# A change to a kernel

A Trainium2 kernel in raw Bass for eight cores. Each change is traced through the code before it is run; then its result is given, and at the end why.

## The inputs

From the reference program:

~~~python
kernel_name = 'mk_decoder_postln_d2_seqx_r8_bf7d46'
~~~

The reference program's inputs, by name, type and shape, before any split over the cores:

~~~text
x: float32 [32, 128, 128]
ctx_1024: float32 [32, 128, 128]
fside_BxSx4_0: float32 [32, 128, 4]
L0_attn_Wq: float32 [128, 128]
L0_attn_bq: float32 [128]
L0_attn_Wk: float32 [32, 128]
L0_attn_bk: float32 [32]
L0_attn_Wv: float32 [32, 128]
L0_attn_bv: float32 [32]
L0_attn_Wo: float32 [128, 128]
L0_attn_bo: float32 [128]
L0_xattn_Wq: float32 [128, 1024]
L0_xattn_Wk: float32 [128, 1024]
L0_xattn_Wv: float32 [128, 1024]
L0_xattn_Wo: float32 [1024, 128]
L0_ffn_switch_w: float32 [128, 8]
L0_ffn_switch_b: float32 [8]
L0_ffn_w1: float32 [8, 128, 512]
L0_ffn_b1: float32 [8, 512]
L0_ffn_w2: float32 [8, 512, 128]
L0_ffn_b2: float32 [8, 128]
L1_attn_w_qkv: float32 [3072, 128]
L1_attn_w_out: float32 [128, 1024]
L1_attn_b_out: float32 [128]
L1_xattn_Wq: float32 [1024, 128]
L1_xattn_bq: float32 [1024]
L1_xattn_Wk: float32 [1024, 128]
L1_xattn_bk: float32 [1024]
L1_xattn_Wv: float32 [1024, 128]
L1_xattn_bv: float32 [1024]
L1_xattn_Wo: float32 [128, 1024]
L1_xattn_bo: float32 [128]
L1_xattn_Wg: float32 [16, 8]
L1_xattn_bg: float32 [16]
L1_ffn_router_w: float32 [128, 8]
L1_ffn_router_b: float32 [8]
L1_ffn_w1: float32 [8, 128, 512]
L1_ffn_b1: float32 [8, 512]
L1_ffn_w2: float32 [8, 512, 128]
L1_ffn_b2: float32 [8, 128]
~~~

## The kernel

This version passes the check below. Parts that the changes do not touch are left out, as marked.

~~~python
from contextlib import ExitStack
import numpy as np
import concourse.bass as bass
from concourse import mybir
F32 = mybir.dt.float32
BF16 = mybir.dt.bfloat16
I32 = mybir.dt.int32
NO_SIGN = 0x7FFFFFFF
ALU = mybir.AluOpType
ACT = mybir.ActivationFunctionType
AX = mybir.AxisListType
NCORES = 8
NB = 32 // NCORES
S = 128
D = 128
H = 16
G = 4
HG = H // G
E = 8
F = 512
FC = F // 128
HB = 2
HALVES = NB // HB
TB = HB * S
EPS = 1e-5
CLIP = 1e-6
NEG = -1e30
TWO_PI_HI = 6.28125
TWO_PI_LO = 2 * np.pi - 6.28125
MAGIC = 1.5 * 2.0 ** 23
ANGLE_MAX = 3.1415925
PREPARE_AT, INVERT_AT = (4, 0), (4, 3)
DISTANCE_AT, FLOOR_AT, LOG_AT = ((5, 0), (6, 0)), ((5, 1), (6, 1)), (6, 3)
DIFFERENCE_AT = ((8, 1), (8, 2))
ANGLE_AT = (((8, 3), (9, 0), (9, 1)), ((9, 2), (9, 3), (10, 0)))
BOUND_AT, SINE_AT = ((10, 1), (10, 2)), (11, 3)
SCHEDULE = (
    (("rope", -1),),
    (("rope", 0),),
    (("rope", 1),),
    (("rope", 2),),
    (("rope", 3), ("cross0", -1)),
    (("rope", 4), ("cross0", 0), ("geometry", 4)),
    (("rope", 5), ("cross0", 1), ("geometry", 5)),
    (("rope", 6), ("cross0", 2), ("geometry", 6)),
    (("cross0", 3), ("experts0", -1)),
    (("experts0", 0), ("cross0", 4), ("geometry", 8)),
    (("cross0", 5), ("experts0", 1), ("levels", -2), ("geometry", 9)),
    (("experts0", 2), ("levels", -1), ("cross1", -3), ("geometry", 10)),
    (("experts0", 3), ("geometry", 11), ("levels", 0)),
    (("levels", 1), ("cross1", -2)),
    (("levels", 2),),
    (("levels", 3), ("cross1", -1)),
    (("cross1", 0), ("levels", 4)),
    (("cross1", 1),),
    (("cross1", 2),),
    (("cross1", 3), ("experts1", -1)),
    (("experts1", 0), ("cross1", 4)),
    (("cross1", 5), ("experts1", 1)),
    (("experts1", 2),),
    (("experts1", 3),),
)
class Core:
    def __init__(self, nc, stack, dram):
        self.nc, self.stack, self.dram = nc, stack, dram
        self.sems = {}
        self.freed = {}
        self.started = self.sem("constants_set")
        self.stored = self.sem("outputs_stored")
        self.bank = [stack.enter_context(nc.psum_tensor(f"bank{i}", [128, 512], F32)) for i in range(8)]
        self.x_all = self.sb("x_all", [128, NB * D])
        self.xT_all = self.sb("xT_all", [128, NB * S])
        self.cT_all = self.sb("cT_all", [128, NB * S])
        self.logits_all = self.sb("logits_all", [128, NB * E])
        self.ident = self.sb("ident", [128, 128])
        self.half_power = self.sb("half_power", [128, HB])
        self.eps_tile = self.sb("eps_tile", [128, HB])
        self.zeros = self.sb("zeros", [128, 1])
        self.quarter_turn = self.sb("quarter_turn", [128, 1])
        self.half = self.sb("half", [128, 1])
        self.dve_mark = self.sb("dve_mark", [128, 1])
        self.att_wo = self.sb("att_wo", [128, H * 64 // 128, D])
        self.att_w = [self.sb(f"att_w{n}", [128, H * 64]) for n in "qkv"]
        self.late_mem = self.sb("late_mem", [128, 4 * H * 64])
        self.late_w = [self.late_mem[:, i * H * 64:(i + 1) * H * 64] for i in range(3)]
        self.late_wo = self.late_mem[:, 3 * H * 64:4 * H * 64].rearrange("p (c n) -> p c n", n=D)
        self.qT_mem = self.sb("qT_mem", [128, 2, 8 * 192])
        self.kT_mem = self.sb("kT_mem", [128, 2, 8 * 224])
        self.val_mem = self.sb("val_mem", [128, 2, H * 68])
        self.probs_mem = self.sb("probs_mem", [128, G, HG * S])
        self.ctx_mem = self.sb("ctx_mem", [128, 2, H, 64])
        self.ctxT_mem = self.sb("ctxT_mem", [128, 8, S])
        self.s_x = self.sem("x_loaded")
        self.s_ctx = self.sem("context_loaded")
        self.att_loaded = self.sem("att_weights_loaded")
        self.lev_loaded = self.sem("lev_weights_loaded")
        self.late_loaded = self.sem("late_weights_loaded")
    def sb(self, name, shape, dt=F32, stack=None):
        return (stack or self.stack).enter_context(self.nc.sbuf_tensor(name, shape, dt))
    def sem(self, name):
        if name not in self.sems:
            self.sems[name] = self.nc.alloc_semaphore(name)
        return self.sems[name]
    def wait_apart(self, v, sem, value):
        v.wait_ge(sem, value)
        v.tensor_copy(self.dve_mark[:, :], self.eps_tile[:, 0:1])
    def take_banks(self, rank, **of):
        self.freed[rank] = {int(name[4:]): told for name, told in of.items()}
        return self.freed, rank
def claim(engine, before, *banks):
    freed, rank = before
    for bank in banks:
        users = [r for r in range(rank) if bank in freed.get(r, ())]
        if users:
            engine.wait_ge(*freed[users[-1]][bank])
def broadcast_rows(ap, n):
    return bass.AP(tensor=ap.tensor, offset=ap.offset, ap=[[0, n]] + [list(p) for p in ap.ap])
class Geometry:
    NJ = 8
    PB = NB // 2
    K = 64
    W = NJ * S
    ANGLE_STEPS = 5 * PB
    def __init__(self, core, emb):
        NJ, PB, W = self.NJ, self.PB, self.W
        self.core, self.dram, self.emb = core, core.dram, emb
        used = 0
        def part(n):
            nonlocal used
            used += n
            return core.late_mem[:, used - n:used]
        self.pos = part(PB * W)
        BOXES = 2 * PB * (S + NJ)
        self.boxes = part(BOXES)
        used -= BOXES
        self.lo, self.hi, self.lo_j, self.hi_j = part(PB * S), part(PB * S), part(PB * NJ), part(PB * NJ)
        self.size, self.size_j = part(PB * S), part(PB * NJ)
        self.quarter_turn = core.quarter_turn
        self.sines, self.cosines = self.pos, core.late_mem[:, PB * W:2 * PB * W]
        self.turns = self.cosines[:, (PB - 1) * W:PB * W]
        self.s_in = core.sem("geo_boxes_loaded")
        self.s_pre = core.sem("geo_prepared")
        self.s_inv = core.sem("geo_sizes_inverted")
        self.s_dist = core.sem("geo_distance_step")
        self.s_floor = core.sem("geo_floor_step")
        self.s_log = core.sem("geo_logs_ready")
        self.s_diff = core.sem("geo_difference_ready")
        self.s_ang = core.sem("geo_angle_step")
        self.s_abs = core.sem("geo_abs_ready")
        self.s_feat = core.sem("geo_features_ready")
        self.s_out = core.sem("geo_stored")
    def load(self, sp):
        sp.dma_start(self.boxes, self.dram["boxes_wide"]).then_inc(self.s_in, 16)
    def store(self, sp):
        for trig, t in enumerate((self.sines, self.cosines)):
            sp.wait_ge(self.s_feat, trig + 1)
            sp.dma_start(self.emb[:, trig, :, :].rearrange("q p w -> p q w"),
                         t.rearrange("p (q w) -> p q w", q=self.PB)).then_inc(self.s_out, 16)
    def pair(self, t, q):
        return t[:, q * self.W:(q + 1) * self.W]
    def by_pairs(self, t, q, r0, r1):
        return self.pair(t, q)[r0:r1].rearrange("p (n m) -> p n m", n=self.NJ)
    def grid(self, t, q, r0, r1):
        return t[r0:r1, q * S:(q + 1) * S].rearrange("p (a n) -> p a n", a=1).broadcast_to([r1 - r0, self.NJ, S])
    def columns(self, t, q, r0, r1):
        return t[r0:r1, q * self.NJ:(q + 1) * self.NJ].rearrange("p (n a) -> p n a", a=1)\
            .broadcast_to([r1 - r0, self.NJ, S])
    def gpsimd(self, pool):
        K = self.K
        def prepare():
            lo, hi, lo_j, hi_j = self.lo, self.hi, self.lo_j, self.hi_j
            pool.wait_ge(self.s_in, 16)
            pool.tensor_tensor(self.size, hi, lo, ALU.subtract)
            pool.tensor_tensor(self.size_j, hi_j, lo_j, ALU.subtract).then_inc(self.s_pre, 1)
            pool.wait_ge(self.s_pre, 1)
            pool.tensor_scalar(self.size, self.size, 1.0, 1.0, ALU.mult, ALU.add)
            pool.tensor_scalar(self.size_j, self.size_j, 1.0, 1.0, ALU.mult, ALU.add).then_inc(self.s_pre, 1)
            pool.tensor_tensor(lo[0:K], lo[0:K], hi[0:K], ALU.add)
            pool.tensor_tensor(lo_j[0:K], lo_j[0:K], hi_j[0:K], ALU.add).then_inc(self.s_pre, 1)
            pool.wait_ge(self.s_pre, 3)
            pool.tensor_scalar(lo[0:K], lo[0:K], 0.5, 0.0, ALU.mult, ALU.add)
            pool.tensor_scalar(lo_j[0:K], lo_j[0:K], 0.5, 0.0, ALU.mult, ALU.add).then_inc(self.s_pre, 1)
        def quarter(k, g):
            if (k, g) == PREPARE_AT:
                prepare()
        return quarter
    def vector(self, v):
        K, pos = self.K, self.pos
        def distance(q):
            t = self.by_pairs(pos, q, 0, K)
            v.wait_ge(self.s_pre, 4)
            v.tensor_tensor(t, self.grid(self.lo, q, 0, K), self.columns(self.lo_j, q, 0, K), ALU.subtract)\
                .then_inc(self.s_dist, 1)
            v.wait_ge(self.s_inv, 1)
            v.wait_ge(self.s_dist, 2 * q + 1)
            v.tensor_tensor(t, t, self.grid(self.size, q, 0, K), ALU.mult).then_inc(self.s_dist, 1)
        def floor(q):
            t = self.pair(pos, q)[0:K]
            v.wait_ge(self.s_dist, 2 * q + 2)
            v.tensor_scalar(t.bitcast(I32), t.bitcast(I32), NO_SIGN, None, ALU.bitwise_and).then_inc(self.s_floor, 1)
            v.wait_ge(self.s_floor, 2 * q + 1)
            v.tensor_scalar(t, t, 0.001, None, ALU.max).then_inc(self.s_floor, 1)
        def difference(q):
            v.wait_ge(self.s_log, 1)
            v.tensor_tensor(self.by_pairs(pos, q, K, 128), self.grid(self.lo, q, K, 128),
                            self.columns(self.lo_j, q, K, 128), ALU.subtract).then_inc(self.s_diff, 1)
        def angle(q, part):
            t, m, n = self.pair(pos, q), self.turns, 5 * q
            if part == 0:
                v.wait_ge(self.s_log, 2)
                v.wait_ge(self.s_diff, q + 1)
                v.tensor_scalar(t, t, 100.0, None, ALU.mult).then_inc(self.s_ang, 1)
                v.wait_ge(self.s_ang, n + 1)
                v.tensor_scalar(m, t, float(1 / (2 * np.pi)), MAGIC, ALU.mult, ALU.add).then_inc(self.s_ang, 1)
            elif part == 1:
                v.wait_ge(self.s_ang, n + 2)
                v.tensor_scalar(m, m, MAGIC, None, ALU.subtract).then_inc(self.s_ang, 1)
                v.wait_ge(self.s_ang, n + 3)
                v.scalar_tensor_tensor(out=t, in0=m, scalar=-TWO_PI_HI, in1=t, op0=ALU.mult, op1=ALU.add)\
                    .then_inc(self.s_ang, 1)
            else:
                v.wait_ge(self.s_ang, n + 4)
                v.scalar_tensor_tensor(out=t, in0=m, scalar=-TWO_PI_LO, in1=t, op0=ALU.mult, op1=ALU.add)\
                    .then_inc(self.s_ang, 1)
        def bound(q):
            t = self.pair(pos, q)
            v.wait_ge(self.s_ang, self.ANGLE_STEPS)
            v.tensor_scalar(t, t, ANGLE_MAX, -ANGLE_MAX, ALU.min, ALU.max).then_inc(self.s_abs, 1)
            v.wait_ge(self.s_abs, 2 * q + 1)
            v.tensor_scalar(self.pair(self.cosines, q).bitcast(I32), t.bitcast(I32), NO_SIGN, None, ALU.bitwise_and)\
                .then_inc(self.s_abs, 1)
        def quarter(k, g):
            if (k, g) == INVERT_AT:
                v.wait_ge(self.s_pre, 2)
                v.reciprocal(self.size[0:K], self.size[0:K]).then_inc(self.s_inv, 1)
            for q in range(self.PB):
                if (k, g) == DISTANCE_AT[q]:
                    distance(q)
# ... lines 239 to 247 left out
    def scalar(self, act):
        K = self.K
        def logs():
            act.wait_ge(self.s_pre, 2)
            act.activation(self.lo[K:128], self.size[K:128], ACT.Ln)
            act.activation(self.lo_j[K:128], self.size_j[K:128], ACT.Ln).then_inc(self.s_log, 1)
            act.wait_ge(self.s_floor, 2 * self.PB)
            act.activation(self.pos[0:K], self.pos[0:K], ACT.Ln).then_inc(self.s_log, 1)
        def quarter(k, g):
            if (k, g) == LOG_AT:
                logs()
            elif (k, g) == SINE_AT:
                act.preload_act_table(ACT.Sin)
                act.wait_ge(self.s_abs, 2 * self.PB)
                act.activation(self.sines, self.pos, ACT.Sin).then_inc(self.s_feat, 1)
                act.activation(self.cosines, self.cosines, ACT.Sin, bias=self.quarter_turn[:, :], scale=-1.0)\
                    .then_inc(self.s_feat, 1)
                act.preload_act_table(ACT.Exp)
        return quarter
class Tail:
    def __init__(self, core, st, name, bank, bias=None, router=None, x_ready=None, b0=0, done=0):
        self.core, self.bank, self.bias, self.router, self.x_ready = core, bank, bias, router, x_ready
        self.b0, self.done = b0, done
        self.steps = 3 + (bias is not None)
        sb = lambda n, shape: core.sb(f"{name}{b0}_{n}", shape, stack=st)
# ... lines 273 to 277 left out
        sem = lambda n: core.sem(f"{name}_{n}")
# ... lines 279 to 288 left out
    def before(self, b):
        return self.done + self.steps * (b - self.b0)
    def tokens(self, t, b):
        return t[:, (b % NB) * 128:(b % NB + 1) * 128]
# ... lines 293 to 307 left out
    def rsqrt(self, pool, b):
        pool.wait_ge(self.res_step, self.before(b + 1))
        pool.tensor_tensor(self.vpe[:, :], self.mv[:, 1:2], self.core.eps_tile[:, 0:1], ALU.add)\
            .then_inc(self.eps_added, 1)
        pool.wait_ge(self.eps_added, b + 1)
        pool.tensor_tensor(self.rstd[:, :], self.vpe[:, :], self.core.half_power[:, 0:1], ALU.pow)\
            .then_inc(self.rstd_ready, 1)
    def normalise(self, v, b):
        v.wait_ge(self.rstd_ready, b + 1)
        v.tensor_scalar(self.tokens(self.core.x_all, b), self.res[:, :], self.mv[:, 0:1], self.rstd[:, 0:1],
                        ALU.subtract, ALU.mult).then_inc(self.xn_ready, 1)
    def turn_x(self, pe, b, bank):
        pe.wait_ge(self.xn_ready, b + 1)
        pe.transpose(bank, self.tokens(self.core.x_all, b), self.core.ident[:, :]).then_inc(self.x_turned, 1)
    def move_xT(self, act, b, bank):
        act.wait_ge(self.x_turned, b + 1)
        act.activation(self.tokens(self.core.xT_all, b), bank, ACT.Copy).then_inc(self.x_moved, 1)
    def route(self, pe, b):
        pe.wait_ge(self.x_moved, b + 1)
        pe.matmul(self.bank[:, S:S + E], self.tokens(self.core.xT_all, b), self.router[0], start=True, stop=True)\
            .then_inc(self.logits_ready, 1)
    def move_logits(self, v, b):
        v.wait_ge(self.logits_ready, b + 1)
        lb = b % NB
        v.tensor_tensor(self.core.logits_all[:, lb * E:(lb + 1) * E], self.bank[:, S:S + E], self.router[1],
                        ALU.add).then_inc(self.logits_moved, 1)
    def bank_free(self, pe, b):
        pe.wait_ge(self.x_moved, b + 1)
        pe.wait_ge(self.logits_moved, b + 1)
class Phase:
    def __init__(self, tensor=None, scalar=None, vector=None, gpsimd=None):
        self.tensor, self.scalar, self.vector, self.gpsimd = tensor, scalar, vector, gpsimd
def rope_phase(core, st, scratch):
    dram = core.dram
    HD, VW = 8, 32
    sb = lambda n, shape: core.sb(f"rope_{n}", shape, stack=st)
    sem = lambda n: core.sem(f"rope_{n}")
# ... lines 345 to 387 left out
    X_LOADS = 2
    tail = Tail(core, st, "rope", bank_t, bias[:, :], None, lambda b: (core.s_x, 16 * X_LOADS))
    core.take_banks(0, bank0=(s_shift, G * NB), bank1=(s_shift, G * NB), bank2=(s_pT, G * NB), bank3=(s_raw, NB),
                    bank4=(s_mov[0], 2 * NB), bank5=(s_mov[1], NB), bank6=(s_cTm, NB), bank7=(tail.x_moved, NB))
    FIRST_LOADS = 3
    def load(sp):
        sp.dma_start(core.xT_all[:, :], dram["xT"]).then_inc(s_w, 16)
        sp.dma_start(first[:, :], dram["a0_first"]).then_inc(s_w, 16)
        sp.dma_start(core.ident[:, :], dram["identity"]).then_inc(s_w, 16)
    def load_rest(sp):
        sp.dma_start(core.x_all[:, :], dram["x"]).then_inc(core.s_x, 16)
        sp.dma_start(out_w[:, :], dram["a0_out"]).then_inc(core.s_x, 16)
# ... lines 400 to 442 left out
        def turn_back(b):
            pe.wait_ge(s_raw, b + 1)
            if b > 0:
                pe.wait_ge(s_cTm, b)
            for i in range(HG):
                mm = pe.transpose(bank_b[:, i * S:(i + 1) * S], raw[:, i, :], core.ident[:, :])
            mm.then_inc(s_back, 1)
        def turn_context(b):
            pe.wait_ge(s_norm, b + 1)
            pe.transpose(bank_b[:, 0:S], ctx[:, b % 2, :, :].rearrange("p h d -> p (h d)"),
                         core.ident[:, :]).then_inc(s_cT, 1)
        def project_out(b):
            pe.wait_ge(s_cTm, b + 1)
            if b > 0:
                pe.wait_ge(tail.x_moved, b)
            pe.matmul(bank_t[:, 0:D], ctxT[:, :], wo[:, :], start=True, stop=True).then_inc(tail.out_ready, 1)
        def turn_x(b):
            pe.wait_ge(tail.res_step, tail.before(b) + 1)
            tail.turn_x(pe, b, bank_t[:, 0:S])
        def warm(n):
            zero = kT[:, 1, :, :].rearrange("p g n -> p (g n)").bitcast(BF16)
            for _ in range(n):
                pe.matmul(bank_o[:, :], zero[:, 0:128], zero[:, 0:512], start=True, stop=True)
# ... lines 466 to 505 left out
            def wide(t, a, e):
                return t[:, a:e].rearrange("p (a d) -> p a d", a=1).broadcast_to([128, 20, e - a])
# ... lines 508 to 511 left out
            def by_group(t3):
                return t3.rearrange("p (g i) d -> p g i d", g=G)
# ... lines 514 to 516 left out
        def empty(b, part):
            if part == 0:
                rotate(b)
            if part == 2:
                v.wait_ge(s_prj[1], b + 1)
                v.tensor_copy(val[:, b % 2, :, 0:HD], z[:, 160:192].rearrange("p (h d) -> p h d", d=HD))\
                    .then_inc(s_val, 1)
# ... lines 524 to 578 left out
        def move_probs(b, i):
            act.wait_ge(s_turn, HG * b + i + 1)
            if b > 0:
                act.wait_ge(s_ctx, b)
            act.activation(probsT[:, :, i, :], bank_p[:, :].rearrange("p (g n) -> p g n", g=G), ACT.Copy)\
                .then_inc(s_pT, 1)
# ... lines 585 to 592 left out
        def move_context(b):
            act.wait_ge(s_cT, b + 1)
            act.activation(ctxT[:, :], bank_b[:, 0:S], ACT.Copy).then_inc(s_cTm, 1)
        def move_raw(b):
            act.wait_ge(s_ctx, b + 1)
            if b > 0:
                act.wait_ge(s_back, b)
            act.activation(raw[:, :, :].rearrange("p i n -> p (i n)"), bank_o[:, :], ACT.Copy).then_inc(s_raw, 1)
# ... lines 601 to 623 left out
    def gpsimd(pool):
        def quarter(k, g):
            if g == 2 and 2 <= k < NB + 2:
                tail.rsqrt(pool, k - 2)
        return quarter
# ... lines 629 to 631 left out
def cross_phase(core, st, layer, x_before, xT_before, router, emb=None, scratch=None):
# ... lines 633 to 636 left out
    HD, CH, FILLS = 64, 8, 3
    SCALE = float(HD) ** -0.5
    sb = lambda n, shape, dt=F32: core.sb(f"cross{layer}_{n}", shape, dt, stack=st)
    sem = lambda n: core.sem(f"cross_{n}")
# ... lines 641 to 672 left out
    if boxes:
        KB = 96
# ... lines 675 to 697 left out
    before = core.take_banks(
        1 + 3 * layer, bank0=(s_exp, G * BEND), bank1=(s_exp, G * BEND), bank2=(s_pT, G * BEND),
        bank4=(s_mov[1 if boxes else 0], FILLS * BEND), bank6=(tail.logits_moved, BEND),
        **(dict(bank7=(s_cTm, 2 * BEND), bank5=(s_gated, G * NB), bank3=(s_gated, G * NB)) if boxes
           else dict(bank3=(s_cTm, 2 * BEND), bank5=(s_mov[1], FILLS * BEND))))
    def bank_j(b, k):
        return core.bank[5 if k == 1 and (not boxes or b == B0) else 4]
    def head(g, i):
        return 8 * (g // 2) + 2 * i + g % 2
    def load(sp):
        for t, source in wl:
            sp.dma_start(t, source).then_inc(s_w, 16)
    def load_weights(sp):
        for t, n in zip((wq, wk, wv), "qkv"):
            sp.dma_start(t, dram[f"{w}_w{n}"]).then_inc(w_loaded[0], 16)
        sp.dma_start(wo, dram[w + "_wo"].rearrange("(c p) n -> p c n", p=128)).then_inc(w_loaded[0], 16)
    def load_feats(sp, b):
        par = b % 2
        if b >= 2:
            sp.wait_ge(s_box, 2 * (b - 1))
        for trig in range(2):
            for kind in range(2):
                p, r = 64 * trig + 32 * kind, 64 * kind + 32 * par
                sp.dma_start(feats[p:p + 32, par, :, :].rearrange("p a n -> p (a n)"),
                             emb[b // 2, trig, r:r + 32, :]).then_inc(s_feats[par], 16)
    def tensor(pe):
        def fill(k, b, n):
            if boxes and b > B0 and k == 1:
                pe.wait_ge(s_mov[0], FILLS * b + n + 1)
            elif boxes and b > B0 and (b, n) != (B0 + 1, 0):
                pe.wait_ge(s_mov[1], FILLS * b + n)
            elif b > 0 or n > 0:
                pe.wait_ge(s_mov[k], FILLS * b + n)
# ... lines 731 to 810 left out
        def turn_x(b):
            pe.wait_ge(tail.res_step, tail.before(b) + 1)
            tail.turn_x(pe, b, bank_t[:, 0:S])
        def fold_value_bias():
            pe.wait_ge(s_bias, 1)
            for c in range(CH):
                mm = pe.matmul(bank_t[:, 3 * D:4 * D], bv_wide[:, c, :], wo[:, c, :], start=(c == 0),
                               stop=(c == CH - 1))
            mm.then_inc(s_bias, 1)
# ... lines 820 to 892 left out
        def largest(b, g):
            t = G * b + g
            v.wait_ge(s_scores, t + 1)
            if t >= 2:
                v.wait_ge(s_exp, t - 1)
            v.tensor_reduce(top[:, g % 2, :], bank_s[g % 2][:, :].rearrange("p (h n) -> p h n", h=HG), AX.X, ALU.max,
                            negate=True).then_inc(s_top, 1)
# ... lines 900 to 910 left out
        def move_context(b, half):
            v.wait_ge(s_ctx, 2 * b + half + 1)
            if half == 0 and b > B0:
                v.wait_ge(tail.out_ready, b)
            v.tensor_copy(ctxT[:, 4 * half:4 * half + 4, :].rearrange("p c n -> p (c n)"), bank_o[:, :])\
                .then_inc(s_cTm, 1)
# ... lines 917 to 955 left out
            def normalise_previous():
                if now and g > 0:
                    normalise_probs(b, g - 1)
                elif last and g == 0:
                    normalise_probs(b - 1, 3)
# ... lines 961 to 1007 left out
            h0 = head(g, 0)
            act.activation(probsT[:, h0:h0 + 7:2, :], bank_p[:, :].rearrange("p (h n) -> p h n", h=HG), ACT.Copy)\
                .then_inc(s_pT, 1)
        def exponentials(b, g):
            t = G * b + g
            act.wait_ge(s_top, t + 1)
            if t >= G:
                act.wait_ge(s_turn, t - 3)
            for i in range(HG):
                at, minus_top = bank_s[g % 2][:, i * S:(i + 1) * S], top[:, g % 2, i:i + 1]
                if boxes:
                    ins = act.activation(probs[:, g, i, :], at, ACT.Exp, bias=minus_top)
                else:
                    ins = act.activation(probs[:, g, i, :], at, ACT.Exp, bias=minus_top,
                                         accum_out=sums[:, g, i:i + 1])
            ins.then_inc(s_exp, 1)
        def move_context(b, half):
            act.wait_ge(s_ctx, 2 * b + half + 1)
            if half == 0 and b > B0:
                act.wait_ge(tail.out_ready, b)
            act.activation(ctxT[:, 4 * half:4 * half + 4, :].rearrange("p c n -> p (c n)"), bank_o[:, :],
                           ACT.Copy).then_inc(s_cTm, 1)
        def quarter(k, g):
            b = B0 + k
            now, last, older = 0 <= k < NB, 0 <= k - 1 < NB, k >= 2
            if k <= -2:
                return
            if k == -1:
                if g == 0:
                    act.wait_ge(s_w, 16 * len(wl))
                    if boxes:
                        act.wait_ge(s_bq, 1)
                empty(B0, g)
                if boxes:
                    empty(B0, g, 1)
                return
            if g == 2 and older:
                tail.move_xT(act, b - 2, bank_t[:, 0:S])
            if now and boxes:
                exponentials(b, g)
            if g >= 2 and now:
                move_probs(b, g - 2)
            elif g < 2 and last:
                move_probs(b - 1, g + 2)
            if now and not boxes:
                exponentials(b, g)
            if k + 1 < NB:
                empty(b + 1, g)
            if last and boxes and g % 2 == 0:
                move_context(b - 1, g // 2)
        return quarter
    def gpsimd(pool):
        def quarter(k, g):
            if g == 0 and k >= 2:
                tail.rsqrt(pool, B0 + k - 2)
        return quarter
    phase = Phase(tensor, scalar, vector, gpsimd)
    phase.load, phase.load_weights, phase.load_feats, phase.tail = load, load_weights, load_feats, tail
    phase.projected = [(s, FILLS * BEND) for s in s_prj]
    return phase
class Experts:
    GATE_STEPS, GATE_EXP = (9, 18), (2, 8)
    def __init__(self, core):
        self.core = core
        sb, sem = core.sb, lambda n: core.sem("experts_" + n)
        self.w1 = sb("experts_w1", [128, 2, E, F])
        self.w2 = sb("experts_w2", [128, E, FC, D])
        self.b1 = sb("experts_b1", [128, 2, E, FC])
        self.b2 = sb("experts_b2", [128, E * D])
        self.order = sb("experts_order", [128, E])
        self.hid = sb("experts_hidden", [128, 2, FC, TB])
        self.acc = sb("experts_acc", [128, 2, HB, D])
        self.gates = sb("experts_gates", [128, 2, HB, E])
        self.t_a = sb("experts_t_a", [128, HB, E])
        self.t_b = sb("experts_t_b", [128, HB, E])
        self.t_c = sb("experts_t_c", [128, HB, E])
        self.m_a = sb("experts_m_a", [128, HB])
        self.m_b = sb("experts_m_b", [128, HB])
        self.m_c = sb("experts_m_c", [128, HB])
        self.m_d = sb("experts_m_d", [128, HB])
        self.m_e = sb("experts_m_e", [128, HB])
        self.stats = sb("experts_stats", [128, HB, 6])
        self.mv = sb("experts_mv", [128, HB, 2])
        self.vpe = sb("experts_vpe", [128, HB])
        self.rstd = sb("experts_rstd", [128, HB])
        self.s_small = sem("biases_loaded")
        self.s_w1 = sem("w1_loaded")
        self.s_w2 = sem("w2_loaded")
        self.s_gate = sem("gate_step")
        self.s_gexp = sem("gate_exp")
        self.s_b2 = sem("second_biases_loaded")
        self.s_h = sem("hidden_ready")
        self.s_a = sem("activated")
        self.s_y = sem("y_ready")
        self.s_bias = sem("bias_added")
        self.s_acc = sem("accumulated")
        self.s_norm = sem("norm_step")
        self.s_eps = sem("eps_added")
        self.s_rs = sem("rstd_ready")
        self.s_xn = sem("xn_ready")
    def load_small(self, sp):
        for layer in range(2):
            sp.dma_start(self.b1[:, layer, :, :].rearrange("p e c -> p (e c)"), self.core.dram[f"f{layer}_b1"])\
                .then_inc(self.s_small, 16)
        sp.dma_start(self.order[:, :], broadcast_rows(self.core.dram["order"], 128)).then_inc(self.s_small, 16)
    def load_b2(self, sp, layer):
        if layer > 0:
            sp.wait_ge(self.s_xn, HALVES * layer)
        sp.dma_start(self.b2[:, :], broadcast_rows(self.core.dram[f"f{layer}_b2"].rearrange("e d -> (e d)"), 128))\
            .then_inc(self.s_b2, 16)
    def load_w1(self, sp, layer, pair):
        sp.dma_start(self.w1[:, layer, 2 * pair:2 * pair + 2, :],
                     self.core.dram[f"f{layer}_w1"][2 * pair:2 * pair + 2].rearrange("e p f -> p e f"))\
            .then_inc(self.s_w1, 16)
    def load_w2(self, sp, layer):
        if layer > 0:
            sp.wait_ge(self.s_y, E * HALVES * layer)
        for e in range(E):
            sp.dma_start(self.w2[:, e, :, :],
                         self.core.dram[f"f{layer}_w2"][e].rearrange("(c p) n -> p c n", p=128))\
                .then_inc(self.s_w2, 16)
    def layer(self, layer, tail, tail_batches):
        core = self.core
        top2 = layer == 1
        func = ACT.Relu if top2 else ACT.Gelu_apprx_tanh
        bank_h, at_y = core.bank[0:2], (3, 5) if top2 else (7,)
        STEPS = E * HALVES
        before = core.take_banks(2 + 3 * layer, bank0=(self.s_a, FC * STEPS * (layer + 1)),
                                 bank1=(self.s_acc, STEPS) if layer == 0 else (self.s_a, FC * STEPS * 2),
                                 **{f"bank{n}": (self.s_acc, STEPS * (layer + 1)) for n in at_y})
        def step_of(k, g):
            tile, e = HALVES * layer + k // 2, 4 * (k % 2) + g
            return tile, e, E * tile + e
        def tokens(t, tile):
            c0 = (tile % HALVES) * TB
            return t[:, c0:c0 + TB]
        def gate_steps(tile):
            return sum(HALVES * n for n in self.GATE_STEPS[:layer]) + (tile % HALVES) * self.GATE_STEPS[layer]
        def hidden_chunk(c):
            return bank_h[c // 2][:, (c % 2) * TB:(c % 2 + 1) * TB]
        def y_half(i):
            if i == STEPS - 1:
                return bank_h[1][:, 0:TB]
            return core.bank[at_y[i % len(at_y)]][:, (i % 2) * TB:(i % 2 + 1) * TB]
        def tensor(pe):
            def hidden(tile, e, i):
                if e == 0:
                    pe.wait_ge(tail.x_moved, tail_batches + HB * (tile % HALVES + 1))
                for half in range(2):
                    if i > 0:
                        pe.wait_ge(self.s_a, FC * (i - 1) + 2 * half + 2)
                    for c in (2 * half, 2 * half + 1):
                        mm = pe.matmul(hidden_chunk(c), self.w1[:, layer, e, c * 128:(c + 1) * 128],
                                       tokens(core.xT_all, tile), start=True, stop=True)
                    mm.then_inc(self.s_h, 1)
            def values(i):
                e = i % E
                pe.wait_ge(self.s_a, FC * (i + 1))
                if i >= len(at_y) and i != STEPS - 1:
                    pe.wait_ge(self.s_acc, i + 1 - len(at_y))
                for t in range(HB):
                    for c in range(FC):
                        mm = pe.matmul(y_half(i)[:, t * D:(t + 1) * D], self.hid[:, i % 2, c, t * S:(t + 1) * S],
                                       self.w2[:, e, c, :], start=(c == 0), stop=(c == FC - 1))
                mm.then_inc(self.s_y, 1)
            def quarter(k, g):
                tile, e, i = step_of(k, g)
                first, last = i % STEPS == 0, i % STEPS == STEPS - 1
                if k == -1:
                    return
                if first:
                    pe.wait_ge(self.s_small, 16 * 3)
                    pe.wait_ge(self.s_w1, 16 * E // 2 * (layer + 1))
                    pe.wait_ge(self.s_w2, 16 * E * (layer + 1))
                    claim(pe, before, 0, 1)
                hidden(tile, e, i)
                if first:
                    claim(pe, before, *at_y)
                else:
                    values(i - 1)
                if last:
                    values(i)
            return quarter
        def scalar(act):
            def exponentials(tile):
                act.wait_ge(self.s_gate, gate_steps(tile) + self.GATE_EXP[layer])
                if top2:
                    act.activation(self.m_e[:, :], self.m_d[:, :], ACT.Exp).then_inc(self.s_gexp, 1)
                else:
                    act.activation(self.t_b[:, :, :], self.t_c[:, :, :], ACT.Exp).then_inc(self.s_gexp, 1)
            def quarter(k, g):
                tile, e, i = step_of(k, g)
                if k == -1:
                    if g == 3:
                        act.wait_ge(self.s_small, 16 * 3)
                        exponentials(tile + 1)
                        if not top2:
                            act.preload_act_table(func)
                    return
                if e == 0 and i % STEPS > 0:
                    exponentials(tile)
                    if not top2:
                        act.preload_act_table(func)
                for c in range(FC):
                    act.wait_ge(self.s_h, 2 * i + c // 2 + 1)
                    act.activation(self.hid[:, i % 2, c, :], hidden_chunk(c), func,
                                   bias=self.b1[:, layer, e, c:c + 1]).then_inc(self.s_a, 1)
                if e == E - 1 and i % STEPS < STEPS - 1 and not top2:
                    act.preload_act_table(ACT.Exp)
            return quarter
        def vector(v):
            def choose(tile, part):
                n = gate_steps(tile)
                if part == 1:
                    n += 8 if top2 else 6
                lb = HB * (tile % HALVES)
                t_a, t_b, t_c = self.t_a, self.t_b, self.t_c
                m_a, m_b, m_c, m_d, m_e = self.m_a, self.m_b, self.m_c, self.m_d, self.m_e
                gates = self.gates[:, tile % 2, :, :]
                lg = core.logits_all[:, lb * E:(lb + HB) * E].rearrange("p (b e) -> p b e", e=E)
                rank = self.order[:, :].rearrange("p (a e) -> p a e", a=1).broadcast_to([128, HB, E])
                def step(ins):
                    nonlocal n
                    n += 1
                    ins.then_inc(self.s_gate, 1)
                def did(ins):
                    step(ins)
                    v.wait_ge(self.s_gate, n)
                def wide(t):
                    return t[:, :].rearrange("p (b a) -> p b a", a=1).broadcast_to([128, HB, E])
                def first_of_largest(source, top, pick):
                    did(v.tensor_tensor(pick, source, wide(top), ALU.is_equal))
                    did(v.tensor_tensor(t_a[:, :, :], pick, rank, ALU.mult))
                    did(v.tensor_reduce(m_b[:, :], t_a[:, :, :], AX.X, ALU.max))
                    did(v.tensor_tensor(pick, t_a[:, :, :], wide(m_b), ALU.is_equal))
                if part == 0:
                    v.wait_ge(tail.logits_moved, tail_batches + HB * (tile % HALVES + 1))
                    did(v.tensor_reduce(m_a[:, :], lg, AX.X, ALU.max))
                    if not top2:
                        step(v.tensor_tensor(t_c[:, :, :], lg, wide(m_a), ALU.subtract))
                    first_of_largest(lg, m_a, gates)
                    if top2:
                        did(v.scalar_tensor_tensor(out=t_b[:, :, :], in0=gates, scalar=NEG, in1=lg, op0=ALU.mult,
                                                   op1=ALU.add))
                        did(v.tensor_reduce(m_c[:, :], t_b[:, :, :], AX.X, ALU.max))
                        step(v.tensor_tensor(m_d[:, :], m_c[:, :], m_a[:, :], ALU.subtract))
                elif not top2:
                    v.wait_ge(self.s_gexp, tile + 1)
                    did(v.tensor_reduce(m_c[:, :], t_b[:, :, :], AX.X, ALU.add))
                    did(v.reciprocal(m_c[:, :], m_c[:, :]))
                    did(v.tensor_tensor(gates, gates, wide(m_c), ALU.mult))
                else:
                    first_of_largest(t_b[:, :, :], m_c, t_c[:, :, :])
                    v.wait_ge(self.s_gexp, tile + 1)
                    did(v.tensor_scalar(m_a[:, :], m_e[:, :], 1.0, None, ALU.add))
                    did(v.reciprocal(m_a[:, :], m_a[:, :]))
                    step(v.tensor_tensor(gates, gates, wide(m_a), ALU.mult))
                    did(v.tensor_tensor(m_b[:, :], m_e[:, :], m_a[:, :], ALU.mult))
                    did(v.tensor_tensor(t_c[:, :, :], t_c[:, :, :], wide(m_b), ALU.mult))
# ... lines 1267 to 1344 left out
def levels_phase(core, st, x_before):
    dram = core.dram
    HD, CH = 64, 8
    PAIRS, COARSE = 48, 64
    WIDE = COARSE + S
    VW = HD + 4
    FILLS = 3
    sb = lambda n, shape, dt=F32: core.sb(f"levels_{n}", shape, dt, stack=st)
    sem = lambda n: core.sem(f"levels_{n}")
# ... lines 1354 to 1400 left out
    SETS = 7
    COARSE_STEPS = 5
    before = core.take_banks(3, bank0=(s_norm, G * NB), bank1=(s_norm, G * NB), bank2=(s_shift, 2 * NB),
                             bank3=(s_shift, 2 * NB), bank4=(s_mov[0], FILLS * NB), bank5=(s_mov[1], FILLS * NB),
                             bank6=(tail.x_moved, NB), bank7=(tail.res_step, tail.before(NB)))
    def heads(g):
        return [8 * (g % 2) + 2 * i + g // 2 for i in range(HG)]
    def load(sp):
        for t, source in wl:
            sp.dma_start(t, source).then_inc(s_w, 16)
    def load_weights(sp, projected, projected_out):
        for read in projected:
            sp.wait_ge(*read)
        for t, n in zip(core.att_w, "qkv"):
            sp.dma_start(t[:, :], dram[f"a1_w{n}"]).then_inc(core.lev_loaded, 16)
        sp.wait_ge(*projected_out)
        sp.dma_start(wo[:, :, :], dram["a1_wo"].rearrange("(c p) n -> p c n", p=128)).then_inc(core.lev_loaded, 16)
    def bank_to_store(copy, par, f):
        bank = bank_j[f % 2]
        h0 = 4 * (f % 2)
        if f < 4:
            return copy((qT, kT)[f // 2][:, par, h0:h0 + 4, COARSE:WIDE], bank[:, :].rearrange("p (c n) -> p c n", c=4))
        return copy(val[:, par, 2 * h0:2 * h0 + 8, 0:HD], bank[:, :].rearrange("p (h d) -> p h d", d=HD))
    def tensor(pe):
        def turn_in(b):
            pe.wait_ge(*x_before(b))
            if b > 0:
                pe.wait_ge(s_xe, b)
            pe.transpose(bank_x[:, (b % 2) * S:(b % 2 + 1) * S], core.x_all[:, b * D:(b + 1) * D],
                         core.ident[:, :]).then_inc(s_in, 1)
        def turn_x(b):
            if b == 0:
                pe.wait_ge(s_xe, NB)
            else:
                pe.wait_ge(tail.x_moved, b)
            tail.turn_x(pe, b, bank_x[:, 2 * S:3 * S])
        def pair_and_four(t, a, z):
            return t[:, a:2 * z - a].rearrange("p (a n) -> p a n", a=2)[:, :, 0:16]
# ... lines 1439 to 1479 left out
        def weigh_values(b, g):
            X = g // 2
# ... lines 1482 to 1503 left out
        def project_out(b):
            pe.wait_ge(s_cTm, 2 * (b + 1))
            for c in range(CH):
                mm = pe.matmul(bank_t[:, 0:D], ctxT[:, c, :], wo[:, c, :], start=(c == 0), stop=(c == CH - 1))
            mm.then_inc(tail.out_ready, 1)
# ... lines 1509 to 1596 left out
        def move_in(b):
            act.wait_ge(s_in, b + 1)
            act.activation(xT_in[:, b % 2, :], bank_x[:, (b % 2) * S:(b % 2 + 1) * S], ACT.Copy).then_inc(s_xe, 1)
        def exponentials(b, X):
            act.wait_ge(s_shift, 2 * b + X + 1)
            act.activation(probs[:, X, :, :].rearrange("p h n -> p (h n)"),
                           shifted[:, X, :, :].rearrange("p h n -> p (h n)"), ACT.Exp,
                           scale=float(HD) ** -0.5).then_inc(s_exp, 1)
        def empty(b, *fills):
            if b >= NB:
                return
            for f in fills:
                act.wait_ge(s_prj[f % 2], FILLS * b + f // 2 + 1)
                bank_to_store(lambda o, i: act.activation(o, i, ACT.Copy), b % 2, f).then_inc(s_mov[f % 2], 1)
        def move_context(b, half):
            act.wait_ge(s_cT, 2 * b + half + 1)
            act.activation(ctxT[:, 4 * half:4 * half + 4, :].rearrange("p c n -> p (c n)"), bank_t[:, :], ACT.Copy)\
                .then_inc(s_cTm, 1)
# ... lines 1615 to 1769 left out
            n = COARSE_STEPS * b + 3 * k
            for j in range(2):
                pool.wait_ge(s_mov[j], FILLS * b + k + 1)
            x = t[:, :, COARSE + t0:COARSE + t0 + 2 * PAIRS]
            pool.tensor_tensor(t[:, :, 0:PAIRS], x[:, :, 0:2 * PAIRS:2], x[:, :, 1:2 * PAIRS:2], ALU.add)\
                .then_inc(s_pool, 1)
            pool.wait_ge(s_pool, n + 1)
            pool.tensor_tensor(t[:, :, PAIRS:COARSE], t[:, :, p0:p0 + 32:2], t[:, :, p0 + 1:p0 + 32:2], ALU.add)\
                .then_inc(s_pool, 1)
            if k == 0:
                pool.wait_ge(s_pool, n + 2)
                pool.tensor_copy(t[:, :, 16:32], t[:, :, PAIRS:COARSE]).then_inc(s_pool, 1)
        def place(b, X):
            pool.wait_ge(s_fineT, 2 * b + X + 1)
            pool.tensor_tensor(probsT[0:32, X, :, 33:64:2], fineT[0:32, X, :, 0:16],
                               core.zeros[0:32, :].rearrange("p (a n) -> p a n", a=1).broadcast_to([32, 8, 16]),
                               ALU.add)
            pool.tensor_copy(probsT[0:64, X, :, 67:128:4], fineT[0:64, X, :, 16:32]).then_inc(s_placed, 1)
        def quarter(k, g):
            if k == -2:
                if g == 0:
                    pool.wait_ge(s_w, 16 * len(wl))
                    pool.memset(probsT[:, :, :, :], 0.0).then_inc(s_set, 1)
                    pool.memset(fine[:, :, :, :], 0.0).then_inc(s_set, 1)
                return
            if k == -1:
                if g == 2:
                    coarse(0, 0)
                elif g == 3:
                    coarse(0, 1)
                return
            if k == NB:
                if g == 1:
                    tail.rsqrt(pool, k - 1)
                return
            if g == 1:
                if k + 1 < NB:
                    coarse(k + 1, 0)
                place(k, 0)
                if k > 0:
                    place(k, 1)
            elif g == 2:
                if k + 1 < NB:
                    coarse(k + 1, 1)
                if k == 0:
                    place(k, 1)
                if k >= 1:
                    tail.rsqrt(pool, k - 1)
        return quarter
    phase = Phase(tensor, scalar, vector, gpsimd)
    phase.s_xe = s_xe
    phase.load, phase.load_weights, phase.tail = load, load_weights, tail
    return phase
def decoder_kernel(nc, dram, out, emb):
    with ExitStack() as stack:
        core = Core(nc, stack, dram)
        experts = Experts(core)
        cross0 = cross_phase(core, stack, 0, lambda b: (rope.tail.xn_ready, b + 1),
                             lambda b: (rope.tail.x_moved, b + 1), "f0_router")
        with ExitStack() as st:
            rope = rope_phase(core, st, experts.hid[:, :, :, :].rearrange("p a c n -> p (a c n)"))
        experts0 = experts.layer(0, cross0.tail, 0)
        levels = levels_phase(core, stack, lambda b: (experts.s_xn, b // HB + 1))
        geometry = Geometry(core, emb)
        cross1 = cross_phase(core, stack, 1, lambda b: (levels.tail.xn_ready, b - NB + 1),
                             lambda b: (levels.tail.x_moved, b - NB + 1), "f1_router", emb,
                             experts.hid[:, 0, :, :].rearrange("p c n -> p (c n)"))
        experts1 = experts.layer(1, cross1.tail, NB)
        phases = dict(rope=rope, cross0=cross0, experts0=experts0, levels=levels, cross1=cross1, experts1=experts1,
                      geometry=Phase(scalar=geometry.scalar, vector=geometry.vector, gpsimd=geometry.gpsimd))
        with nc.Block() as block:
            @block.sync
            def _(sp):
                rope.load(sp)
                rope.load_rest(sp)
                sp.dma_start(core.cT_all[:, :], dram["ctxT"]).then_inc(core.s_ctx, 16)
                experts.load_w1(sp, 0, 0)
                experts.load_w1(sp, 0, 1)
                cross0.load(sp)
                cross0.load_weights(sp)
                experts.load_small(sp)
                geometry.load(sp)
                experts.load_b2(sp, 0)
                experts.load_w2(sp, 0)
                experts.load_w1(sp, 0, 2)
                experts.load_w1(sp, 0, 3)
                sp.wait_ge(rope.tail.x_moved, NB)
                levels.load(sp)
                cross1.load(sp)
                levels.load_weights(sp, cross0.projected, (cross0.tail.out_ready, NB))
                experts.load_w1(sp, 1, 0)
                experts.load_w1(sp, 1, 1)
                geometry.store(sp)
                sp.wait_ge(geometry.s_out, 32)
                cross1.load_weights(sp)
                cross1.load_feats(sp, 0)
                cross1.load_feats(sp, 1)
                experts.load_b2(sp, 1)
                experts.load_w1(sp, 1, 2)
                cross1.load_feats(sp, 2)
                experts.load_w2(sp, 1)
                experts.load_w1(sp, 1, 3)
                cross1.load_feats(sp, 3)
                for h in range(HALVES):
                    sp.wait_ge(experts.s_xn, HALVES + h + 1)
                    sp.dma_start(out[h * HB:(h + 1) * HB, :, :].rearrange("b p n -> p b n"),
                                 core.x_all[:, h * TB:(h + 1) * TB].rearrange("p (b n) -> p b n", b=HB))\
                        .then_inc(core.stored, 16)
                sp.wait_ge(core.stored, 16 * HALVES)
            @block.tensor
            def _(pe):
                run(phases, lambda p: p.tensor, pe)
            @block.scalar
            def _(act):
                run(phases, lambda p: p.scalar, act)
            @block.vector
            def _(v):
                run(phases, lambda p: p.vector, v)
            @block.gpsimd
            def _(pool):
                pool.memset(core.half_power[:, :], -0.5)
                pool.memset(core.zeros[:, :], 0.0)
                pool.memset(core.half[:, :], 0.5)
                pool.memset(core.quarter_turn[:, :], float(np.pi / 2))
                pool.memset(core.eps_tile[:, :], EPS).then_inc(core.started, 1)
                pool.wait_ge(core.started, 1)
                run(phases, lambda p: p.gpsimd, pool)
def run(phases, program, engine):
    quarters = {name: program(p)(engine) for name, p in phases.items() if program(p)}
    for slots in SCHEDULE:
        for g in range(4):
            for name, k in slots:
                if name in quarters:
                    quarters[name](k, g)
def constants():
    f = np.float32
    c = {"identity": np.eye(128, dtype=f)}
    inv_freq = (f(1.0) / f(10000.0) ** (np.arange(0, 8, 2, dtype=f) / f(8))).astype(f)
    ang = (np.arange(S, dtype=f)[:, None] * inv_freq[None, :]).astype(f)
    cos, sin = np.cos(ang).astype(f), np.sin(ang).astype(f)
    c["rope_cos"] = np.concatenate([cos, cos], 1)
    c["rope_sin"] = np.concatenate([-sin, sin], 1)
    c["order"] = np.arange(E, 0, -1).astype(f)
    r = np.arange(32)
    near = (r[:, None] // 16 == r[None, :] // 16) & (r[None, :] <= r[:, None])
    far = r[:, None] // 16 == r[None, :] // 16
    m = np.where(np.concatenate([near, far], 1), 0.0, NEG).astype(f)
    c["level_mask"] = np.tile(m, (4, 1))
    q = np.arange(128) // 32
    c["quadrant"] = (q[:, None] == np.arange(4)[None, :]).astype(f)
    lw = np.array([[1, 0, 0, 0], [.5, 1, 0, 0], [.25, .25, 1, 0], [.25, .25, .5, 1]], dtype=f)
    c["level_weight"] = lw[q]
    c["level_scale"] = np.where(np.arange(128) % 32 < 16, 1 / 4, 1 / 16).astype(f)[:, None]
    return c
def host_arrays(x, ctx_1024, fside_BxSx4_0, **w):
    a = {k: np.asarray(v) for k, v in w.items()}
    x, ctx, box = np.asarray(x), np.asarray(ctx_1024), np.asarray(fside_BxSx4_0)
    cst = constants()
    def rows(t):
        return np.repeat(t[None, :], 128, 0)
    c = {"x": x.transpose(1, 0, 2).reshape(S, -1), "xT": x.transpose(2, 0, 1).reshape(D, -1),
         "ctxT": ctx.transpose(2, 0, 1).reshape(D, -1)}
    boxT = box.transpose(0, 2, 1)
    wide, few = [], []
    for side in range(2):
        t = boxT[:, 2 * side:2 * side + 2, :].reshape(NB // 2, 2, 2, S)
        wide.append(np.repeat(t.transpose(1, 2, 0, 3).reshape(4, NB // 2 * S), 16, 0))
        few.append(t.reshape(NB // 2, 2, 2, 8, 16).transpose(1, 2, 4, 0, 3).reshape(64, NB // 2 * 8))
    corners = np.concatenate(wide + few, 1)
    c["boxes_wide"] = np.concatenate([corners, corners], 0)
    c["a0_first"] = np.concatenate(
        [a["L0_attn_Wq"].T, a["L0_attn_Wk"].T, a["L0_attn_Wv"].T,
         rows(np.concatenate([a["L0_attn_bq"], a["L0_attn_bk"], a["L0_attn_bv"]])),
         cst["rope_cos"], cst["rope_sin"]], 1)
    c["a0_out"] = np.concatenate([a["L0_attn_Wo"].T, rows(a["L0_attn_bo"])], 1)
    for k in ("q", "k", "v", "o"):
        c["x0_w" + k] = a["L0_xattn_W" + k]
        c["x1_w" + k] = a["L1_xattn_W" + k].T
    qkv = a["L1_attn_w_qkv"]
    for i, k in enumerate("qkv"):
        c["a1_w" + k] = qkv[i * 1024:(i + 1) * 1024].T
    c["a1_wo"] = a["L1_attn_w_out"].T
    c["a1_bo"] = a["L1_attn_b_out"]
    for k in ("q", "k", "v"):
        c["x1_b" + k] = a["L1_xattn_b" + k].reshape(8, 128).T
    c["x1_bo"] = a["L1_xattn_bo"]
    c["x1_bg"] = a["L1_xattn_bg"]
    wg = a["L1_xattn_Wg"]
# ... lines 1958 to 1968 left out
BATCHED = ("x", "ctx_1024", "fside_BxSx4_0")
def kernel(**inputs):
# ... lines 1971 to 1974 left out
    for core in range(NCORES):
        mine = {k: np.asarray(v)[core * NB:(core + 1) * NB] if k in BATCHED else v for k, v in inputs.items()}
        per_core.append({"in_" + k: v for k, v in host_arrays(**mine).items()})
    dram = {k[3:]: nc.dram_tensor(k, v.shape, mybir.dt.from_np(v.dtype), kind="ExternalInput").ap()
            for k, v in per_core[0].items()}
    out = nc.dram_tensor("out_x", (NB, S, D), F32, kind="ExternalOutput").ap()
    emb = nc.dram_tensor("box_features", (NB // 2, 2, 128, 8 * S), F32, kind="Internal").ap()
# ... lines 1982 to 1985 left out
~~~

## The check

Each version is built for the chip and then run in the instruction-level simulator with its race detector on. The run must end, and the outputs must be finite and agree with the reference within bounds. A version can fail by a data race, a semaphore race, a deadlock, NaN or inf, wrong values, a read of memory that it has not written, or a refusal by the build. The simulator fills memory that was never written with NaN and refuses most reads of bytes that still belong to an earlier tile.

## Change 1, to the kernel above

~~~diff
--- before.py
+++ after.py
@@ -82,6 +82,7 @@
         self.att_wo = self.sb("att_wo", [128, H * 64 // 128, D])
         self.att_w = [self.sb(f"att_w{n}", [128, H * 64]) for n in "qkv"]
         self.late_mem = self.sb("late_mem", [128, 4 * H * 64])
+        self.geo_mem = self.sb("geo_mem", [128, 4 * H * 64])
         self.late_w = [self.late_mem[:, i * H * 64:(i + 1) * H * 64] for i in range(3)]
         self.late_wo = self.late_mem[:, 3 * H * 64:4 * H * 64].rearrange("p (c n) -> p c n", n=D)
         self.qT_mem = self.sb("qT_mem", [128, 2, 8 * 192])
@@ -128,7 +129,7 @@
         def part(n):
             nonlocal used
             used += n
-            return core.late_mem[:, used - n:used]
+            return core.geo_mem[:, used - n:used]
         self.pos = part(PB * W)
         BOXES = 2 * PB * (S + NJ)
         self.boxes = part(BOXES)
@@ -136,7 +137,7 @@
         self.lo, self.hi, self.lo_j, self.hi_j = part(PB * S), part(PB * S), part(PB * NJ), part(PB * NJ)
         self.size, self.size_j = part(PB * S), part(PB * NJ)
         self.quarter_turn = core.quarter_turn
-        self.sines, self.cosines = self.pos, core.late_mem[:, PB * W:2 * PB * W]
+        self.sines, self.cosines = self.pos, core.geo_mem[:, PB * W:2 * PB * W]
         self.turns = self.cosines[:, (PB - 1) * W:PB * W]
         self.s_in = core.sem("geo_boxes_loaded")
         self.s_pre = core.sem("geo_prepared")
@@ -1853,22 +1854,20 @@
                 experts.load_w2(sp, 0)
                 experts.load_w1(sp, 0, 2)
                 experts.load_w1(sp, 0, 3)
+                cross1.load_weights(sp)
+                for pair in range(E // 2):
+                    experts.load_w1(sp, 1, pair)
                 sp.wait_ge(rope.tail.x_moved, NB)
                 levels.load(sp)
                 cross1.load(sp)
                 levels.load_weights(sp, cross0.projected, (cross0.tail.out_ready, NB))
-                experts.load_w1(sp, 1, 0)
-                experts.load_w1(sp, 1, 1)
                 geometry.store(sp)
                 sp.wait_ge(geometry.s_out, 32)
-                cross1.load_weights(sp)
                 cross1.load_feats(sp, 0)
                 cross1.load_feats(sp, 1)
                 experts.load_b2(sp, 1)
-                experts.load_w1(sp, 1, 2)
                 cross1.load_feats(sp, 2)
                 experts.load_w2(sp, 1)
-                experts.load_w1(sp, 1, 3)
                 cross1.load_feats(sp, 3)
                 for h in range(HALVES):
                     sp.wait_ge(experts.s_xn, HALVES + h + 1)
~~~

### Trace

1. The diff, hunk by hunk.
 - `Core.__init__` adds `geo_mem`, `[128, 4096]` F32, 16 KiB per partition.
 - `Geometry.part` slices `geo_mem` instead of `late_mem`; this covers `pos`, `boxes`, `lo`, `hi`, `size` and the `_j` parts.
 - `cosines`, and with it `turns`, moves to `geo_mem`.
 - On the sync queue, `cross1.load_weights(sp)` and all four `experts.load_w1(sp, 1, pair)` move up to directly behind `experts.load_w1(sp, 0, 3)`, ahead of `sp.wait_ge(rope.tail.x_moved, NB)`. Their old places are removed. The buffers are `late_mem` and `w1[:, 1]`; the semaphores are `w_loaded[0]` of cross1 and `s_w1`.

2. Geometry's layout. NB = 4, so PB = 2 and W = 8 * 128 = 1024. `pos` takes columns 0..2047. `BOXES` = 2 * 2 * (128 + 8) = 544, so `boxes` is 2048..2591. After `used -= BOXES`, `lo` is 2048..2303, `hi` 2304..2559, `lo_j` 2560..2575, `hi_j` 2576..2591, `size` 2592..2847 and `size_j` 2848..2863. `cosines` is 2048..4095. Everything ends within 4096. The relative overlaps are those of the old buffer, and the waits on `s_in`, `s_pre`, `s_log`, `s_diff` and `s_ang` are untouched. `geometry.load` writes `boxes` through `self.boxes`, so the new name has its writer.

3. Does another printed line still expect geometry data in `late_mem`? `store` uses `self.sines` and `self.cosines`, both in `geo_mem`. In the printed lines `late_mem` is left with `late_w` and `late_wo`, the home of cross1's weights. The lines assigning `wq`, `wk`, `wv`, `wo` and `w_loaded` are left out.

4. Are the early cross1 weight loads a write over live data? Formerly `sp.wait_ge(geometry.s_out, 32)` protected `late_mem`, because geometry lived there. With geometry in `geo_mem`, that reason is gone, and no printed line has another user of those bytes. The wait still precedes `cross1.load_feats(sp, 0)`, which reads `emb`, so the DRAM write-then-read stays ordered.

5. Space: one buffer of 16 KiB is added. Printed buffers of `Core` and `Experts` come to about 164 KiB before it; the tiles of the cross and levels phases are mostly left out, so the total cannot be formed.

6. Do the layer 1 expert loads overwrite `w1` bytes in use? `w1` has shape `[128, 2, E, F]`, and `load_w1` writes `self.w1[:, layer, 2 * pair:2 * pair + 2, :]`. Layer 0 reads index 0 and the moved loads write index 1. The bytes are disjoint.

7. What of the counter? Every call ends in `.then_inc(self.s_w1, 16)`, for both layers. The layer 0 tensor program waits `pe.wait_ge(self.s_w1, 16 * E // 2 * (layer + 1))`, which is 16 * 8 // 2 * 1 = 64. Layer 0's pairs 0, 1, 2, 3 contribute exactly 64. Layer 1 waits for 128, the sum of all eight.

8. Old order: layer 1's first load came after `levels.load_weights`, which executes `sp.wait_ge(*projected_out)`, that is `cross0.tail.out_ready` >= 4. The fourth context projection needs batch 3's processing. `("experts0", 0)` stands before `("cross0", 4)` in the schedule row, so TensorE meets its wait for 64 at g = 0 of that row before cross0's k = 4 work. The quarter that calls cross0's `project_out` is left out, so its exact place is not confirmed. Either way, that gate stood between the two groups of increments.

9. New order: pair (0, 3), four cross1 weight DMAs, then (1, 0) to (1, 3), with no `wait_ge` among them. `load_w1` itself has no wait, unlike `load_w2` and `load_b2`. Eight DMAs worth 16 each can therefore be in flight on `s_w1`, a possible 128, while TensorE waits for 64.

10. Does issue order on SP close this? The Trainium skill's page "DMA: Bandwidth & Descriptors" says completion is not FIFO per issuing engine, and that two DMAs in flight sharing one semaphore can let a wait pass through the later one's engine completions. So 64 may be, for instance, pairs 0, 1, 2 of layer 0 plus (1, 0), or partial counts from (0, 3) and (1, 0). `hidden` would then read `self.w1[:, 0, 6, ...]` at e = 6 with no proof of arrival. No other printed wait stands for (0, 3): `s_w2` >= 128 covers the second weights and `s_small` the biases.

11. Remaining counters. Layer 1's wait for 128 counts all eight loads and has no later increment. `load_w2(sp, 1)` and `load_b2(sp, 1)` keep their internal waits on `s_y` and `s_xn`. The early loads depend on nothing, so they add no waiting cycle; SP reaches the `x_moved` wait as before.

12. Weighing. The geometry move and the disjoint weight destinations hold. The fault is at `s_w1`: the wait for 64 can be met by layer 1's increments, on every schedule, because nothing orders those increments after the wait. The possible unordered read of `w1[:, 0, 6:8]` is its consequence and ranks second; the unformed space total ranks third. The forecast is a semaphore race on `experts_w1_loaded`.

Verdict before the run: it fails with a semaphore race (chance of passing: 5 in 100).

### Result

The version failed with a semaphore race.

~~~text
SemaphoreRace: PE (I-834) waits for semaphore $108 experts_w1_loaded >= 64, which can be met by SP (I-79) (incremented it to 48), SP (I-80) (incremented it to 64) and also by SP (I-87) (incremented it to 112), SP (I-88) (incremented it to 128): on hardware the wait may pass after either.
~~~

## Trying a fix

Steps 7 to 10 found this: PE (I-834) waits for `experts_w1_loaded` >= 64, and layer 1's SP (I-87) and SP (I-88) raise the shared count to 112 and 128. A repair must count the layers apart; one semaphore each keeps all early loads.

~~~diff
--- before.py
+++ after.py
@@ -1093,5 +1093,5 @@
         self.rstd = sb("experts_rstd", [128, HB])
         self.s_small = sem("biases_loaded")
-        self.s_w1 = sem("w1_loaded")
+        self.s_w1 = [sem(f"w1_loaded{n}") for n in range(2)]
         self.s_w2 = sem("w2_loaded")
         self.s_gate = sem("gate_step")
@@ -1120,5 +1120,5 @@
         sp.dma_start(self.w1[:, layer, 2 * pair:2 * pair + 2, :],
                      self.core.dram[f"f{layer}_w1"][2 * pair:2 * pair + 2].rearrange("e p f -> p e f"))\
-            .then_inc(self.s_w1, 16)
+            .then_inc(self.s_w1[layer], 16)
     def load_w2(self, sp, layer):
         if layer > 0:
@@ -1179,5 +1179,5 @@
                 if first:
                     pe.wait_ge(self.s_small, 16 * 3)
-                    pe.wait_ge(self.s_w1, 16 * E // 2 * (layer + 1))
+                    pe.wait_ge(self.s_w1[layer], 16 * E // 2)
                     pe.wait_ge(self.s_w2, 16 * E * (layer + 1))
                     claim(pe, before, 0, 1)
~~~

Each layer's four loads add 64 to their own semaphore, and each layer waits for exactly 64, so no uncounted increment can meet either wait. One more semaphore is allocated and no SBUF bytes are added. The remaining risk is a left-out line that uses `s_w1`, or a left-out user of `late_mem` or `w1[:, 1]` that the early loads overwrite and the first fault hid. Both look less likely than a pass. Chance of passing: 88 in 100.

The patched version passed the check.

The run confirms the separate counts, though no run was made on a chip. The patch cures the fault, adds no order and gives up nothing of the change. No hunk was tested alone. "A repair must count the layers apart" is too strong: SP could also wait for 64 before layer 1's first `load_w1`. The printed `s_w2` needs no mending, since its layer 1 loads first wait for `s_y`.

## Why change 1 failed

The Trainium skill's DMA page decides this: completion is not FIFO per issuing engine, and in-flight DMAs on one semaphore can fill each other's count. Before the change, `sp.wait_ge(*projected_out)` held layer 1's loads until cross0's fourth output projection, which likely follows TensorE's wait, as its quarter is left out. A chip could start `hidden` on layer 0 weights that have not landed; not run.

The trace in hindsight. The forecast was right, and for the real cause; steps 7, 9 and 10 decided it. Step 5 is false: "come to about 164 KiB before it". The printed `Core` and `Experts` buffers add to about 156 KiB: roughly 93 in `Core` and 63 in `Experts`. Step 8 leaned partly on a left-out quarter, and steps 3 and 4 on the left-out assignments of `wq` to `wo`. The patched version keeps `geo_mem` and the early loads and passes, so the space, geometry and `late_mem` doubts are settled for the check. The possible early read of `w1[:, 0, 6:8]` is a consequence of the same fault, and the patched version does not have it.

When DMA loads move earlier on a queue past a `wait_ge`, check every semaphore they increment for a smaller threshold that any engine still waits on; unless something orders the later loads after that wait, or after the completion of the loads that it counts, each group needs its own semaphore, or the wait must count all the loads.
